# Conditioned layer-norm attention block with a capacity-limited top-8 mixture of experts

A Trainium2 kernel in raw Bass, and a series of changes to it. Each change is traced through the code, then its result is given.

The kernel runs attention over `B` batches and then a mixture of `E` experts, with raw semaphores ordering every engine. In a joined round `it` before the last, the tensor engine finishes attention for batch `it - 1`, computes the twelve `scores_for_max` chunks of batch `it`, and prepares the projections of batch `it + 1`. The chunks rotate through `bank[4]` to `bank[6]`. Each raises `p_s1`, and the vector engine's `maxima` answers with `v_max` so that the bank can be used again. `split_maxima` turns the row maxima into two bf16 parts for the softmax, and `picks` and `slots` route the tokens of the earlier batch to the experts' slots.

## The inputs

The reference program's inputs, by name, type and shape:

~~~text
L0_attn_x: float32 [4, 256, 256]
L0_attn_Wq: float32 [256, 256]
L0_attn_bq: float32 [256]
L0_attn_Wk: float32 [256, 256]
L0_attn_bk: float32 [256]
L0_attn_Wv: float32 [256, 256]
L0_attn_bv: float32 [256]
L0_attn_Wo: float32 [256, 256]
L0_attn_bo: float32 [256]
L0_ffn_router_weight: float32 [64, 256]
L0_ffn_gate_up_proj: float32 [64, 256, 192]
L0_ffn_down_proj: float32 [64, 96, 256]
L0_c: float32 [4, 256]
L0_wmod: float32 [256, 1536]
~~~

## The kernel

This version passes the check below. Parts that the changes do not touch are left out, as marked.

~~~python
import concourse.bass as bass
from concourse import mybir
from contextlib import ExitStack
def adaln_moe_program(nc, x, wqkvT, bias, woT, routerT, gate_up, down, cond, wmod,
                      rope, consts, token_ids, token_row, out):
    FP32, BF16, FP16 = mybir.dt.float32, mybir.dt.bfloat16, mybir.dt.float16
    I32, U32, FP32R = mybir.dt.int32, mybir.dt.uint32, mybir.dt.float32r
    ACT, ALU, AX = mybir.ActivationFunctionType, mybir.AluOpType, mybir.AxisListType
    B, S, H = x.shape
    P = 128
    TPB = S // P
    HC = H // P
    NH = 16
    D = H // NH
    E, _, GU = gate_up.shape
    I = GU // 2
    K = 8
    CAP = 128
    TOK = B * S
    SLOTS = E * CAP
    ROW = H + 4
    NACC = 3
    RING = 16
    SPREAD = tuple(range(8, 58, 7))
    OWN = SPREAD + tuple(range(E - 4, E))
    ADDED = tuple(e for e in range(E) if e not in OWN)
    NADD = len(ADDED)
    NPICK = len(OWN)
    NSPREAD = len(SPREAD)
    QUARTER = TOK // 4
    LOW_BITS = 12
    CUTS = 4
    ACCROWS = TOK + CAP
    EW = HC * (GU + 1) + H
    EARLY = 32
    GRP = 8
    SCALE = 1.0 / float(D) ** 0.5
    EPS = 1e-5
    FAR = -3.0e38
    BIGSLOT = 2 * SLOTS
    NEG = 2 * NH
    BEHIND = (6, 7)
    SCATTERED = K * (B * TPB - 1) - len(BEHIND)
    slot_rows = nc.dram_tensor("slot_rows", [SLOTS, ROW], FP32, kind="Internal").ap()
    sums = [nc.dram_tensor(f"sum{a}", [ACCROWS, H], FP32, kind="Internal").ap() for a in range(NACC)]
    mod_dram = nc.dram_tensor("mod_rows", [B, 2 * H], FP32, kind="Internal").ap()
    ctx = ExitStack()
    with ctx:
        def sb(name, shape, dt=FP32):
            return ctx.enter_context(nc.sbuf_tensor(name, shape, dt))
        def sem(name):
            return ctx.enter_context(nc.semaphore(name))
# ... lines 53 to 63 left out
        NXE = 8
# ... lines 65 to 91 left out
        SC = TPB * S - P
# ... lines 93 to 111 left out
        rope1 = scratch([TPB, 2 * H])
        q_split = scratch([TPB, NH, 4, D], FP16)
        k_split = scratch([TPB, NH, 4, D], FP16)
        wqkv_sb = scratch([HC, 3 * H])
        AFTER_PV = 5
        AFTER_O = 8
        AFTER_RESIDUAL = 11
        AFTER_QK = 19
        ANYTIME = 28
        at = EARLY * EW + 3 * 512 + TPB * NH * 32
        before = region(arena, at, at + NH * S // 4)
        bias_p = before([3, P], BF16, parts=4 * H // P)
        at += NH * S // 4 + 512
        before = region(arena, at, at + TPB * H)
        bias_f = before([2, P], parts=4 * H // P)
        at += TPB * H + 2 * HC * S + HC * H + 3 * H
        before = region(arena, at, at + 2 * 4 * SC)
        wmod_sb = before([HC, 6 * H])
        early = region(stage, 0, stage.shape[1])
        rope_sb = sb("rope_sb", [P, TPB, 2, D])
        kz = sb("kz", [P, NH, S], FP16)
        kz_part = [kz[:, 2 * n:2 * n + 2, :].bitcast(FP32).rearrange("p a d -> p (a d)") for n in range(8)]
        ye_ring = [ye_more[:, n, :] for n in range(5)] + kz_part[4:8] + kz_part[0:4]
        ye_ring += [rows[:, t, 0:H] for t in range(TPB)] + [zero_row[:, 0:H]]
        sent = early([2, TPB, ROW])
        sent_idx = early([2, TPB, K], U32)
        rows2 = early([TPB, ROW])
        slot_idx2 = early([TPB, K], U32)
        ident16 = early([P], FP16)
        identb = early([P], BF16)
        maskb = early([P], BF16)
        maskTb = early([P], BF16)
        prefixb = early([P], BF16)
        onesb = sb("onesb", [P, P], BF16)[:, :]
        pickb = early([NH, P], BF16)
        ones3 = early([P], BF16, parts=3)
        bias3 = early([4 * H], BF16, parts=3)
        condT = sb("condT", [P, 4, HC, B])
        modT = sb("modT", [P, 4, B])
        modT2 = sb("modT2", [P, 4, B])
        stats = sb("stats", [P, B * TPB, 6])
        mv1 = sb("mv1", [P, B * TPB, 2])
        neg_mean = sb("neg_mean", [P, B * TPB])
        dump = h2T
        rs1 = sb("rs1", [P, 4, B * TPB])
        mv2 = sb("mv2", [P, TPB, 2])
        rs2 = sb("rs2", [P, 4, TPB])
        rmax = sb("rmax", [P, TPB, NH])
        negr = early([TPB, NH])
        neg2 = early([TPB, 2, NH], BF16)
        negT = early([TPB + 1, P], BF16)
        rden = sb("rden", [P, TPB, NH])
        logit = early([TPB, E])
        logit_rep = early([TPB, E])
        top8 = sb("top8", [P, TPB, K])
        exp8 = sb("exp8", [P, TPB, K])
        sum8 = sb("sum8", [P, TPB])
        sel = early([TPB, E], BF16)
        seen = early([TPB + 1, E], BF16)
        code = early([2, TPB, E])
        code8 = sb("code8", [P, TPB, K])
        slot_idx = sb("slot_idx", [P, TPB, K], U32)
        bank = [ctx.enter_context(nc.psum_tensor(f"bank{i}", [P, 512], FP32)) for i in range(8)]
        bank16 = [b[:, :].bitcast(FP16) for b in bank]
# ... lines 176 to 221 left out
        a_kT = sem("kT_ready")
        p_s1 = sem("scores_for_max")
        v_max = sem("max_taken")
        v_neg = sem("neg_max_split")
# ... lines 226 to 295 left out
        def picked(n, c0, c1):
            return own[n][:, c0:c1]
        def own_high(n):
            return own[n][:, TOK:TOK + H]
        def own_low(n):
            return own[n][:, TOK + H:TOK + 2 * H]
        def sum_of(i):
            return i % NACC
        def adds_before(i, a):
            return sum(1 for n in range(i) if sum_of(n) == a)
        fold_order = sorted(range(NACC), key=lambda a: max(i for i in range(NADD) if sum_of(i) == a))
        whole = fold_order[0]
        def late_bank(b, t):
            return bank[b + t][:, 0:H] if b == B - 1 else bank[b][:, t * H:(t + 1) * H]
        ALL = range(TPB)
        chunks = [(g, 0, 4, 0) for g in range(4)] + [(g, i0, 2, 1) for g in range(4) for i0 in (0, 2)]
        def back_bank(what, alt):
            return bank[{"attT": (6, 3), "o": (7, 1, 0), "h2T": (0, 2), "router": (7, 1)}[what][alt]]
        def probs_last(n):
            return last_probs[:, n % 3, :]
        def tiles(ts):
            return slice(ts[0], ts[-1] + 1)
        def own_rows(b):
            return isinstance(b, int) and b == B - 2
        def rows_of(b):
            return rows2 if own_rows(b) else rows
        def slots_of(b):
            return slot_idx2 if own_rows(b) else slot_idx
        def wait_rows_free(eng, b):
            eng.wait_ge(g_free, (1, 2, 1, 3)[b] if isinstance(b, int) else b + 1)
        def router_column(k, e0, e1):
            c = k * (GU + 1) + GU
            return expert_w[:, e0:e1, c:c + 1]
        def router_entries(k, e0, e1):
            return router_sb[:, k, e0:e1].rearrange("p (e o) -> p e o", o=1)
        r2 = rope2.rearrange("p (t h) -> p t h", t=TPB)
        def rope_part(t, n):
            return (rope1[:, t, n * H:(n + 1) * H].rearrange("p (h o d) -> p h o d", h=NH, o=1)
                    .broadcast_to([P, NH, 2, D]))
# ... lines 335 to 337 left out
            def link(ins):
                n[0] += 1
                ins.then_inc(chain, 1)
                eng.wait_ge(chain, n[0])
            def clear():
                eng.sem_clear(chain)
                n[0] = 0
            return link, clear
        @block.sync
        def _(sp):
# ... lines 348 to 414 left out
            def load_eight(i):
                for j in range(GRP):
                    load_slots(i, j, False)
            for e in range(GRP, 6 * GRP):
# ... lines 419 to 421 left out
                if e in token_behind:
                    c = token_behind[e]
                    sp.dma_start(token_sb[:, c:c + QUARTER],
                                 token_row[:, c:c + QUARTER].broadcast_to([P, QUARTER])).then_inc(s_tr, 16)
            with sp.Fori(6, E // GRP) as i:
                load_eight(i)
# ... lines 428 to 438 left out
        def _(pool):
# ... lines 440 to 519 left out
            def scatter(b):
# ... lines 521 to 529 left out
                for t in range(TPB):
                    pool.wait_ge(v_slot, TPB * b + t + 1)
                    for k in range(K):
# ... lines 533 to 536 left out
                        pool.indirect_dma_start(
                            slot_rows, bass.IndirectOffsetOnAxis(ap=idx[:, t, k:k + 1], axis=0),
                            src[:, t, :], None, bounds_check=last_slot,
                            oob_is_err=False).then_inc(g_scat, 16)
                        if b < B - 2 and (t, k) == (0, 0):
                            fresh_rows((1, B - 1)[b]).then_inc(g_free, 1)
            def scatter_last(t, k, signal):
# ... lines 544 to 551 left out
            for k in range(K):
                if k not in BEHIND:
                    scatter_last(0, k, g_scat)
            pool.wait_ge(a_rows, B + 1)
# ... lines 556 to 573 left out
        def _(act):
# ... lines 575 to 584 left out
            def front(it):
                act.wait_ge(p_xnT, it + 1)
                for k in range(HC):
                    nc.scalar.activation(h1T[:, k, :], bank[3][:, k * S:(k + 1) * S], ACT.Identity,
                                         bias=modT[:, k, bass.ts(it, 1)], scale=modT[:, 2 + k, bass.ts(it, 1)]).then_inc(a_h1T, 1)
            def high(it, t):
                act.wait_ge(v_rope, TPB * it + t + 1)
                nc.scalar.activation(q_split[:, t, :, 0:2, :], rope_part(t, 0), ACT.Copy).then_inc(a_hi, 1)
                nc.scalar.activation(k_split[:, t, :, 0::2, :], rope_part(t, 1), ACT.Copy).then_inc(a_hi, 1)
            def softmax(b, it):
                n = 0
                for g in range(4):
                    if g >= 2:
                        act.wait_ge(p_pv, 4 * b + g - 1)
                    for part in range(3):
                        act.wait_ge(p_s2, 12 * b + n + 1)
                        dst = probT[:, g % 2, part * 512:(part + 1) * 512]
                        nc.scalar.activation(dst, bank[4 + n % 3][:, :], ACT.Exp, scale=SCALE).then_inc(a_exp, 1)
                        n += 1
                    if it is not None and g in (1, 2):
                        high(it, g - 1)
                    if g >= 2:
                        half = g - 2
                        act.wait_ge(p_pv, 4 * b + 2 * half + 2)
                        nc.scalar.activation(att_sb[:, half, :], bank[7][:, :], ACT.Copy).then_inc(a_att, 1)
            def v_copy(it):
                act.wait_ge(p_v, TPB * (it + 1))
                nc.scalar.activation(v_aug[:, :, :, 0:D], bank[3][:, :].rearrange("p (t h d) -> p t h d", t=TPB, h=NH),
                                     ACT.Copy).then_inc(a_vaug, 1)
            def k_copy(it, t):
                act.wait_ge(p_qkT, 4 * it + 2 * t + 2)
                src = bank16[(0, 3)[t]].rearrange("p (g q) -> p g q", q=P)
                for half in range(2):
                    r = slice(64 * half, 64 * half + 64)
                    nc.scalar.activation(kz[r, half::2, t * P:(t + 1) * P], src[r, :, :], ACT.Copy).then_inc(a_kT, 1)
            def att_copy(ts, n, alt):
# ... lines 621 to 654 left out
            def statistics(n0, n1):
                for n in range(n0, n1):
                    link(nc.scalar.activation(dump[:, n % TPB, :], x_sb[:, n, :], ACT.Identity, scale=1.0 / H,
                                              accum_out=mv1[:, n, 0:1]))
                link(nc.scalar.activation(neg_mean[:, n0:n1], mv1[:, n0:n1, 0], ACT.Copy, scale=-1.0 / float(H) ** 0.5))
                for n in range(n0, n1):
                    last = nc.scalar.activation(dump[:, n % TPB, :], x_sb[:, n, :], ACT.Square, scale=1.0 / float(H) ** 0.5,
                                                bias=neg_mean[:, n:n + 1], accum_out=mv1[:, n, 1:2])
                    if n < n1 - 1:
                        link(last)
                last.then_inc(a_stat, 1)
# ... lines 666 to 772 left out
            def high_of_own(n):
                act.wait_ge(v_cut, n + 1)
                nc.scalar.activation(own_high(n), own_cut[:, n % CUTS, :], ACT.Copy).then_inc(a_high, 1)
            for s in range(E + 3):
                expert_steps(s // GRP, s % GRP, s < GRP, s >= E)
# ... lines 778 to 782 left out
        def _(pe):
# ... lines 784 to 809 left out
            def front(it):
                if not isinstance(it, int) or it > 0:
                    pe.wait_ge(a_kT, 2 * TPB * it)
                pe.wait_ge(v_xn, it + 1)
                for t in range(TPB):
                    for k in range(HC):
                        last = nc.tensor.transpose(bank[3][:, k * S + t * P:k * S + (t + 1) * P],
                                                   xn[:, t, k * P:(k + 1) * P], ident)
                last.then_inc(p_xnT, 1)
            def qkv(it, t, what=(0, 1)):
                pe.wait_ge(a_h1T, HC * (it + 1))
                for n in what:
                    dst, c0, c1 = ((bank[1 + t][:, :], 0, 2 * H), (bank[3][:, t * H:(t + 1) * H], 2 * H, 3 * H))[n]
                    for k in range(HC):
                        mm(dst, h1T[:, k, t * P:(t + 1) * P], wqkv_sb[:, k, c0:c1], start=k == 0, stop=False)
                    if isinstance(it, int) and it == 0 and t == 0:
                        pe.wait_ge(s_b3, 48)
                    mm(dst, ones3, bias3[:, c0:c1], start=False, stop=True).then_inc((p_qkv, p_v)[n], 1)
            def split_transposes(it, t):
                pe.wait_ge(v_split, TPB * it + t + 1)
                if t == 1:
                    pe.wait_ge(a_vaug, it + 1)
                for src, bk in ((q_split, (1, 2)[t]), (k_split, (0, 3)[t])):
                    flat = src[:, t, :, :, :].rearrange("p h a c -> p (h a c)")
                    for g in range(NH // 2):
                        last = nc.tensor.transpose(bank16[bk][:, g * P:(g + 1) * P], flat[:, g * P:(g + 1) * P], ident16)
                    last.then_inc(p_qkT, 1)
            def scores_for_max(it, n0, n1, b):
                for n in range(n0, n1):
                    g, i0, nh, qt = chunks[n]
                    if n in (0, 4):
                        pe.wait_ge(v_qT, TPB * it + qt + 1)
                        pe.wait_ge(a_kT, 2 * (TPB * it + qt + 1))
                    heads = groups[g][i0:i0 + nh]
                    bk = bank[4 + n % 3]
                    if n >= 3:
                        pe.wait_ge(v_max, 12 * it + n - 2)
                    w = (qt + 1) * P
                    view = bk[:, 0:len(heads) * w].rearrange("p (h k) -> p h k", k=w)
                    mm(view[:, :, w - P:w], identb, maskb[:, None, :].broadcast_to([P, len(heads), P]),
                       start=True, stop=False, skip_group_check=True)
                    for i, h in enumerate(heads):
                        last = mm(view[:, i, :], qT[:, h // 2, qt * P:(qt + 1) * P], kz[:, h, 0:w],
                                  start=False, stop=i == len(heads) - 1, skip_group_check=True)
                    last.then_inc(p_s1, 1)
            def neg_transposes(it):
                pe.wait_ge(v_neg, it + 1)
                if not isinstance(it, int) or it > 0:
                    pe.wait_ge(a_rows, it)
# ... lines 859 to 904 left out
            def att_transposes(b):
                pe.wait_ge(a_att, 2 * b + 2)
                for t in range(TPB):
                    for g in range(4):
                        last = nc.tensor.transpose(bank[4 + t][:, g * P:(g + 1) * P],
                                                   att_sb[:, g // 2, (g % 2) * S + t * P:(g % 2) * S + (t + 1) * P], ident)
                    last.then_inc(p_attq, 1)
            def out_transposes(b, ts, alt):
                for t in ts:
                    pe.wait_ge(v_att, TPB * b + t + 1)
                    for k in range(HC):
                        last = nc.tensor.transpose(back_bank("attT", alt)[:, k * S + t * P:k * S + (t + 1) * P],
                                                   att_tok[:, t, k * P:(k + 1) * P], ident)
                last.then_inc(p_attT, 1)
            def o_proj(ts, n, alt, signal=p_o):
                pe.wait_ge(a_attT, n)
                for t in ts:
                    dst = back_bank("o", alt)[:, t * H:(t + 1) * H]
                    for k in range(HC):
                        mm(dst, attT[:, k, t * P:(t + 1) * P], wo_sb[:, k, :], start=k == 0, stop=False)
                    last = mm(dst, ones3, bias3[:, 3 * H:4 * H], start=False, stop=True)
                last.then_inc(signal, 1)
            def h2_transposes(b, ts, n, alt):
                for t in ts:
                    pe.wait_ge(a_xn2, TPB * b + t + 1)
                    for k in range(HC):
                        last = nc.tensor.transpose(back_bank("h2T", alt)[:, k * S + t * P:k * S + (t + 1) * P],
                                                   r2[:, t, k * P:(k + 1) * P], ident)
                last.then_inc(p_h2T, 1)
            def rows_transposes(ts, alt):
                for t in ts:
                    for k in range(HC):
                        last = nc.tensor.transpose(back_bank("h2T", alt)[:, t * H + k * P:t * H + (k + 1) * P],
                                                   h2T[:, k, t * P:(t + 1) * P], ident)
                last.then_inc(p_rows, 1)
            def router(ts, n, alt):
                pe.wait_ge(a_h2T, HC * n)
                for t in ts:
                    for k in range(HC):
                        last = mm(back_bank("router", alt)[:, t * E:(t + 1) * E], h2T[:, k, t * P:(t + 1) * P],
                                  router_sb[:, k, :], start=k == 0, stop=k == HC - 1)
                last.then_inc(p_log, 1)
            def ranks(ts, n, alt):
                pe.wait_ge(v_sel, n)
                for t in ts:
                    dst = back_bank("router", alt)[:, 256 + t * E:256 + (t + 1) * E]
                    mm(dst, prefixb, sel[:, t, :], start=True, stop=False)
                    last = mm(dst, onesb, seen[:, t, :], start=False, stop=True)
                last.then_inc(p_cum, 1)
            def one_round(it):
                b = it - 1
                attend(b)
                split_transposes(it, 0)
                att_transposes(b)
                split_transposes(it, 1)
                out_transposes(b, ALL, 0)
                scores_for_max(it, 0, 2, b)
                o_proj((0,), it, 2, p_o_front)
                o_proj((1,), it, 0)
                front(it + 1)
                scores_for_max(it, 2, 5, b)
                qkv(it + 1, 0, (0,))
                scores_for_max(it, 5, 6, b)
                qkv(it + 1, 0, (1,))
                scores_for_max(it, 6, 7, b)
                h2_transposes(b, ALL, it, 0)
                scores_for_max(it, 7, 9, b)
                router(ALL, it, 0)
                rows_transposes(ALL, 0)
                scores_for_max(it, 9, 11, b)
                qkv(it + 1, 1, (0,))
                ranks(ALL, it, 0)
                scores_for_max(it, 11, 12, b)
                qkv(it + 1, 1, (1,))
                neg_transposes(it)
            def last_scores(n):
                g, t, kt = (n, 0, 0) if n < 4 else ((n - 4) // 2, 1, n % 2)
                if 2 <= n < 4:
                    pe.wait_ge(a_exp, 12 * (B - 1) + n - 1)
                elif n >= 7:
                    pe.wait_ge(a_exp, 12 * (B - 1) + n - 2)
                view = bank[1 + n % 2 if n < 4 else 4 + n % 3][:, :].rearrange("p (h q) -> p h q", q=P)
                for i, h in enumerate(groups[g]):
                    mm(view[:, i, :], kz[:, h, kt * P:(kt + 1) * P], qT[:, h // 2, t * P:(t + 1) * P],
                       start=i == 0, stop=False, skip_group_check=True)
                    if t == kt and i == 0:
                        corner(view, 4)
                    last = mm(view[:, i, :], pickb[:, h, :], negT[:, t + kt, :],
# ... lines 993 to 1008 left out
            def last_neg_transposes(t):
                pe.wait_ge(v_neg, B + t)
                if t == 1:
                    pe.wait_ge(a_rows, B - 1)
                nc.tensor.transpose(bankb[(3, 0)[t]][0:NEG, t * P:(t + 1) * P],
                                    neg2[:, t, :, :].rearrange("p c h -> p (c h)"), identb).then_inc(p_negT, 1)
            def last_round():
                it, b = B - 1, B - 2
# ... lines 1017 to 1020 left out
                out_transposes(b, ALL, 0)
                scores_for_max(it, 0, 2, b)
                o_proj((0,), it, 0, p_o_front)
                o_proj((1,), it, 1)
                scores_for_max(it, 2, 5, b)
                keep_warm(6)
                scores_for_max(it, 5, 7, b)
                h2_transposes(b, ALL, it, 0)
                scores_for_max(it, 7, 8, b)
                last_neg_transposes(0)
                router(ALL, it, 0)
                scores_for_max(it, 8, 9, b)
                pe.wait_ge(a_negT, TPB * (B - 1) + 1)
                last_scores(0)
                last_scores(1)
                rows_transposes(ALL, 0)
                scores_for_max(it, 9, 10, b)
                ranks(ALL, it, 0)
                last_scores(2)
# ... lines 1040 to 1192 left out
        def _(dve):
            link, clear = linker(dve, vch)
            V = nc.vector
            V.memset(onesb, 1.0).then_inc(v_ones, 1)
            dve.wait_ge(a_tanh, 1)
            link(V.scalar_tensor_tensor(condT[:, 2, :, :], condT[:, 1, :, :], 1.0, condT[:, 0, :, :], ALU.add, ALU.mult))
            V.tensor_scalar(condT[:, 3, :, :], condT[:, 2, :, :], 0.5, None, ALU.mult).then_inc(v_silu, 1)
            def statistics(n0, n1):
                for n in range(n0, n1):
                    link(V.bn_stats(stats[:, n, :], x_sb[:, n, :]))
                for n in range(n0, n1):
                    link(V.bn_aggr(mv1[:, n, :], stats[:, n, :]))
                V.tensor_scalar(rs1[:, 0, n0:n1], mv1[:, n0:n1, 1], EPS, None, ALU.add).then_inc(v_var1, 1)
# ... lines 1206 to 1213 left out
            def modulation_front():
                dve.wait_ge(p_modT, 1)
                modv = bank[4][:, 0:4 * B].rearrange("p (n b) -> p n b", b=B)
                link(V.tensor_copy(modT[:, 0:2, :], modv[:, 0:2, :]))
                V.tensor_scalar(modT[:, 2:4, :], modv[:, 2:4, :], 1.0, None, ALU.add).then_inc(v_modT, 1)
            def modulation_columns():
# ... lines 1220 to 1224 left out
                link(V.tensor_copy(g, bank[7][:, 0:B * 2 * HC].rearrange("p (n b) -> p b n", b=B)))
                link(V.tensor_scalar(mod_t[:, 0, :, :], g, 0.0, 2.0, ALU.is_ge, ALU.mult))
                link(V.tensor_scalar(mod_t[:, 0, :, :], mod_t[:, 0, :, :], 1.0, None, ALU.subtract))
                link(V.scalar_tensor_tensor(mod_t[:, 1, :, :], g, -1.0, g, ALU.mult, ALU.max))
                V.scalar_tensor_tensor(g, mod_t[:, 1, :, :], 0.25, mod_t[:, 0, :, :], ALU.max,
                                       ALU.mult).then_inc(v_mod, 1)
            def normalise(it):
                for t in range(TPB):
                    n = TPB * it + t
                    ins = V.tensor_scalar(xn[:, t, :], x_sb[:, n, :], mv1[:, n, 0:1], rs1[:, 3, bass.ts(n, 1)],
                                          ALU.subtract, ALU.mult)
                    if t == TPB - 1:
                        ins.then_inc(v_xn, 1)
                    else:
                        link(ins)
            def rope_tile(it, t):
                dve.wait_ge(p_qkv, TPB * it + t + 1)
                qk = bank[1 + t][:, :]
                pairs = qk.rearrange("p (m i two) -> p m i two", i=D // 2, two=2)
                r2 = rope2.rearrange("p (m i two) -> p m i two", i=D // 2, two=2)
                heads = 2 * NH
                cos = rope_sb[:, t, 0, None, :].broadcast_to([P, heads, D])
                sin = rope_sb[:, t, 1, :].rearrange("p (i two) -> p i two", two=2)
                link(V.tensor_tensor(rope1[:, t, :].rearrange("p (m d) -> p m d", d=D),
                                     qk.rearrange("p (m d) -> p m d", d=D), cos, ALU.mult))
                for o in range(2):
                    link(V.tensor_tensor(r2[:, :, :, o], pairs[:, :, :, 1 - o],
                                         sin[:, None, :, o].broadcast_to([P, heads, D // 2]), ALU.mult))
                V.tensor_tensor(rope1[:, t, :], rope1[:, t, :], rope2, ALU.add).then_inc(v_rope, 1)
                dve.wait_ge(v_rope, TPB * it + t + 1)
            def low(it, t):
                dve.wait_ge(a_hi, 2 * (TPB * it + t + 1))
                link(V.tensor_tensor(q_split[:, t, :, 2:4, :], rope_part(t, 0), q_split[:, t, :, 0:2, :], ALU.subtract))
                V.tensor_tensor(k_split[:, t, :, 1::2, :], rope_part(t, 1), k_split[:, t, :, 0::2, :],
                                ALU.subtract).then_inc(v_split, 1)
            def q_copy(it, t):
                dve.wait_ge(p_qkT, 4 * it + 2 * t + 1)
                src = bank16[(1, 2)[t]].rearrange("p (g q) -> p g q", q=P)
                V.tensor_copy(qT[:, :, t * P:(t + 1) * P], src).then_inc(v_qT, 1)
            def maxima(it, n0, n1):
                for n in range(n0, n1):
                    g, i0, nh, qt = chunks[n]
                    par, half = g // 2, g % 2
                    dve.wait_ge(p_s1, 12 * it + n + 1)
                    w = (qt + 1) * P
                    src = bank[4 + n % 3][:, 0:nh * w].rearrange("p (h k) -> p h k", k=w)
                    h0 = par + 8 * half + 2 * i0
                    V.tensor_reduce(rmax[:, qt, h0:h0 + 2 * nh - 1:2], src, AX.X, ALU.max).then_inc(v_max, 1)
            def split_maxima(it, ts=range(TPB)):
                dve.wait_ge(v_max, 12 * it + (12 if ts[-1] else 4))
                a = slice(ts[0], ts[-1] + 1)
                link(V.tensor_scalar(negr[:, a, :], rmax[:, a, :], -1.0, None, ALU.mult))
                link(V.tensor_copy(neg2[:, a, 0, :], negr[:, a, :]))
                V.tensor_tensor(neg2[:, a, 1, :], negr[:, a, :], neg2[:, a, 0, :], ALU.subtract).then_inc(v_neg, 1)
            def attention_out(b, ts, banks):
                for t in ts:
                    dve.wait_ge(p_attq, TPB * b + t + 1)
                    src = bank[banks[t]][:, :].rearrange("p (m c) -> p m c", c=32)
                    link(V.reciprocal(rden[:, t, :], src[:, :, D]))
                    dst = att_tok[:, t, :].rearrange("p (m par d) -> p par m d", par=2, d=D)
                    V.tensor_tensor(dst, src[:, :, 0:D].rearrange("p (par m) d -> p par m d", par=2),
                                    rden[:, t, :].rearrange("p (par m o) -> p par m o", par=2, o=1).broadcast_to([P, 2, NH // 2, D]),
                                    ALU.mult).then_inc(v_att, 1)
            def residual(b, ts, n, alt):
                dve.wait_ge(p_o, n)
                dve.wait_ge(s_mb, 48)
                for_all = tiles(ts)
                xb = x_sb[:, bass.ds(TPB * b + ts[0], len(ts)), :]
                link(V.tensor_tensor(r2[:, for_all, :], back_bank("o", alt)[:, :].rearrange("p (t h) -> p t h", t=TPB)[:, for_all, :],
                                     mrow(b, ts), ALU.mult))
                link(V.tensor_tensor(xb, xb, r2[:, for_all, :], ALU.add))
                for t in ts:
# ... lines 1297 to 1300 left out
            def residual_by_tile(b, n, banks):
                dve.wait_ge(s_mb, 48)
                for t, done in ((0, p_o_front), (1, p_o)):
                    dve.wait_ge(done, n)
                    xt = x_sb[:, bass.ds(TPB * b + t, 1), :]
                    rt = r2[:, t:t + 1, :]
                    ot = back_bank("o", banks[t])[:, t * H:(t + 1) * H].rearrange("p (t h) -> p t h", t=1)
                    link(V.tensor_tensor(rt, ot, gaB[:, bass.ds(b, 1), :], ALU.mult))
                    link(V.tensor_tensor(xt, xt, rt, ALU.add))
                    link(V.bn_stats(stats[:, t, :], x_sb[:, TPB * b + t, :]))
                for t in ALL:
                    link(V.bn_aggr(mv2[:, t, :], stats[:, t, :]))
                V.tensor_scalar(rs2[:, 0, :], mv2[:, :, 1], EPS, None, ALU.add).then_inc(v_x2, 1)
            def finish_rstd(ts, n):
                a = tiles(ts)
                dve.wait_ge(a_rs2, n)
                refine(rs2[:, :, a])
                V.scalar_tensor_tensor(rs2[:, 1, a], mv2[:, a, 0], -1.0, rs2[:, 3, a], ALU.mult, ALU.mult).then_inc(v_nm, 1)
            def picks(b, ts, n, alt):
                a = tiles(ts)
                wait_rows_free(dve, b)
                dve.wait_ge(p_log, n)
                lg = back_bank("router", alt)[:, 0:TPB * E].rearrange("p (t e) -> p t e", t=TPB)
                if not isinstance(n, int):
                    link(V.tensor_copy(logit[:, a, :], lg[:, a, :]))
                    lg = logit
                for t in ts:
                    link(V.max(top8[:, t, :], lg[:, t, :]))
                for t in ts:
                    link(V.match_replace(logit_rep[:, t, :], top8[:, t, :], lg[:, t, :], FAR))
                last = V.tensor_tensor(sel[:, a, :], lg[:, a, :], logit_rep[:, a, :], ALU.not_equal)
                if len(ts) == TPB:
                    link(last)
                    last = V.tensor_tensor(seen[:, 1, :], seen[:, 0, :], sel[:, 0, :], ALU.add)
                last.then_inc(v_sel, 1)
                V.tensor_scalar(rows_of(b)[:, a, H:H + 1], top8[:, a, 0:1], -1.0, None, ALU.mult).then_inc(v_top, 1)
                dve.wait_ge(v_sel, n)
                if ts == (0,):
                    link(V.tensor_tensor(seen[:, 1, :], seen[:, 0, :], sel[:, 0, :], ALU.add))
                base = cst[:, None, 4 * P + NH:4 * P + NH + E].broadcast_to([P, len(ts), E])
                link(V.tensor_tensor(code[:, 1, a, :], sel[:, a, :], base, ALU.mult))
            def slots(b, ts, n, alt):
                a = tiles(ts)
                dve.wait_ge(p_cum, n)
                rank = back_bank("router", alt)[:, 256:256 + TPB * E].rearrange("p (t e) -> p t e", t=TPB)[:, a, :]
                link(V.scalar_tensor_tensor(code[:, 0, a, :], rank, -1.0, code[:, 1, a, :], ALU.mult, ALU.add))
                V.scalar_tensor_tensor(code[:, 0, a, :], rank, float(CAP), code[:, 0, a, :], ALU.is_le, ALU.mult).then_inc(v_rank, 1)
                dve.wait_ge(v_rank, n + 1)
                if len(ts) == TPB:
                    link(V.tensor_tensor(seen[:, 0, :], seen[:, TPB - 1, :], sel[:, TPB - 1, :], ALU.add))
                for t in ts:
                    link(V.max(code8[:, t, :], code[:, 0, t, :]))
                dve.wait_ge(a_sum, TPB * b + ts[-1] + 1)
                link(V.reciprocal(rows_of(b)[:, a, H + 1], sum8[:, a]))
                for t in ts:
                    V.tensor_scalar(slots_of(b)[:, t, :], code8[:, t, :], -1.0, float(BIGSLOT), ALU.mult, ALU.add).then_inc(v_slot, 1)
            def n_chain():
                return chain_count[0]
            chain_count = [0]
            plain_link, plain_clear = link, clear
            def link(ins):
                chain_count[0] += 1
                plain_link(ins)
            def clear():
                chain_count[0] = 0
                plain_clear()
            def mrow(b, ts):
                ga = last_ga if isinstance(b, int) and b == B - 1 else gaB[:, bass.ts(b, 1), :]
                return ga.broadcast_to([P, len(ts), H])
            normalise(0)
            modulation_front()
            V.memset(seen[:, :, :], 0.0).then_inc(v_rank, 1)
            dve.wait_ge(v_rank, 1)
            dve.wait_ge(s_x, 16)
            statistics(TPB, 2 * TPB)
            dve.wait_ge(s_c, 16)
            dve.wait_ge(s_rt, 32)
            rope_tile(0, 0)
            rope_tile(0, 1)
            low(0, 0)
            low(0, 1)
            q_copy(0, 0)
            dve.wait_ge(a_rs1, 2)
            refine(rs1[:, :, TPB:2 * TPB])
            normalise(1)
            q_copy(0, 1)
            maxima(0, 0, 4)
            modulation_columns()
            dve.wait_ge(a_stat, 2)
            V.tensor_scalar(rs1[:, 0, 2 * TPB:], mv1[:, 2 * TPB:, 1], EPS, None, ALU.add).then_inc(v_var1, 1)
            maxima(0, 4, 12)
            split_maxima(0)
            dve.wait_ge(a_rs1, 3)
            refine(rs1[:, :, 2 * TPB:])
            def one_round(it):
                b = it - 1
                rope_tile(it, 0)
                rope_tile(it, 1)
                low(it, 0)
                low(it, 1)
                normalise(it + 1)
                q_copy(it, 0)
                attention_out(b, ALL, (4, 5))
                q_copy(it, 1)
                maxima(it, 0, 2)
                residual_by_tile(b, it, (2, 0))
                maxima(it, 2, 3)
                finish_rstd(ALL, it)
                maxima(it, 3, 9)
                picks(b, ALL, it, 0)
                maxima(it, 9, 12)
                split_maxima(it)
                slots(b, ALL, it, 0)
            def last_joined_round():
                it, b = B - 1, B - 2
                rope_tile(it, 0)
                rope_tile(it, 1)
                low(it, 0)
                low(it, 1)
                q_copy(it, 0)
                attention_out(b, ALL, (4, 5))
                q_copy(it, 1)
                maxima(it, 0, 2)
                residual_by_tile(b, it, (0, 1))
                maxima(it, 2, 3)
                finish_rstd(ALL, it)
                maxima(it, 3, 4)
                split_maxima(it, (0,))
                maxima(it, 4, 7)
                picks(b, ALL, it, 0)
                slots(b, ALL, it, 0)
                maxima(it, 7, 12)
                split_maxima(it, (1,))
            with dve.Fori(1, B - 1) as it:
# ... lines 1435 to 1451 left out
            def expert_steps(s):
                j, first, last_ = s % GRP, s < GRP, s >= E
                if not last_:
                    dve.wait_ge(xe_ld[j], 16 * (s // GRP) + 16)
                    V.tensor_copy(meta[:, 0:3, s:s + 1],
                                  xe[:, j, H:H + 3].rearrange("p (c o) -> p c o", o=1)).then_inc(v_meta, 1)
                if not (first and j < 1) and not (last_ and j > 0):
                    q = (j - 1) % GRP
                    gu = bank[2 + q % 2]
                    dve.wait_ge(a_w, s)
                    if not (first and j < 3):
                        dve.wait_ge(p_hidT, s - 2)
                    link(V.scalar_tensor_tensor(hid0[:, q % 2, :], tanhg[:, q % 2, :], 1.0, gu[:, 0:I], ALU.add, ALU.mult))
                    V.scalar_tensor_tensor(hid[:, q % 2, :], hid0[:, q % 2, :], 0.5, gu[:, I:GU],
                                           ALU.mult, ALU.mult).then_inc(v_hid, 1)
                if not (first and j < 3):
                    e, q = s - 3, (j - 3) % GRP
                    dve.wait_ge(p_ye, e + 1)
                    dve.wait_ge(a_w, e + 1)
                    if e in OWN:
                        dst = own_ye[:, OWN.index(e) % CUTS, :]
                    else:
                        i = ADDED.index(e)
                        dst = ye_ring[i % RING]
                        if i >= RING:
                            a = sum_of(i - RING)
                            dve.wait_ge(added[a], 16 * adds_before(i - RING + 1, a))
                    V.tensor_scalar(dst, bank[6 + q % 2][:, 0:H], gatew[:, q:q + 1], meta[:, 1, e:e + 1],
                                    ALU.mult, ALU.mult).then_inc(v_ye, 1)
            def token_of_slot(n):
                e = OWN[n]
                dve.wait_ge(v_meta, e + 1)
                link(V.tensor_copy(token_f[:, n:n + 1], meta[:, 2, e:e + 1].bitcast(I32)))
            def pick_tokens(n, c0, c1):
                if n == 0:
                    dve.wait_ge(s_tr, 64)
                V.tensor_scalar(picked(n, c0, c1), token_sb[:, c0:c1], token_f[:, n:n + 1], None,
                                ALU.is_equal).then_inc(v_pick, (c1 - c0) // QUARTER)
            def cut_of_own(n):
                dve.wait_ge(v_ye, OWN[n] + 1)
                if n >= CUTS:
                    dve.wait_ge(a_high, n - CUTS + 1)
                V.tensor_tensor(own_cut[:, n % CUTS, :].bitcast(I32), own_ye[:, n % CUTS, :].bitcast(I32),
                                mask.broadcast_to([P, H]), ALU.bitwise_and).then_inc(v_cut, 1)
            def low_of_own(n):
                dve.wait_ge(v_cut, n + 1)
                V.tensor_tensor(own_low(n), own_ye[:, n % CUTS, :], own_cut[:, n % CUTS, :],
                                ALU.subtract).then_inc(v_low, 1)
            link(V.memset(mask, -(1 << LOW_BITS)))
            for s in range(E + 3):
                if s < E and s % RING == 0:
                    clear()
                expert_steps(s)
                for n, e in enumerate(SPREAD):
                    if s == e + 1:
                        token_of_slot(n)
                    elif s == e + 4:
                        cut_of_own(n)
                    elif s == e + 5:
                        low_of_own(n)
                    for c, later in enumerate((2, 6, 7, 8) if n < NSPREAD - 1 else (2, 3, 6, 7)):
# ... lines 1513 to 1526 left out
            def out_rows(b):
                return x_sb[:, TPB * b:TPB * b + TPB, :]
            def gated(b):
                s0 = part[:, whole, b, :, :]
                link(V.tensor_tensor(s0, s0, gbB[:, b:b + 1, :].broadcast_to([P, TPB, H]), ALU.mult))
                return V.tensor_tensor(out_rows(b), out_rows(b), s0, ALU.add)
            def gated_late(b):
                dve.wait_ge(p_late, b + 1)
                for t in range(TPB):
                    link(V.tensor_tensor(late_t[:, t, :], late_bank(b, t), gbB[:, b, :], ALU.mult))
                return V.tensor_tensor(out_rows(b), out_rows(b), late_t[:, :, :], ALU.add)
            a0, a1, a2 = fold_order
# ... lines 1539 to 1552 left out
def kernel(**inputs):
# ... lines 1554 to 1558 left out
    B, S, H = a["attn_x"].shape
    D, P, E, CAP = 16, 128, a["ffn_router_weight"].shape[0], 128
# ... lines 1561 to 1594 left out
    args = [nc.dram_tensor(f"in_{n}", v.shape, mybir.dt.from_np(v.dtype), kind="ExternalInput").ap()
            for n, v in arrays.items()]
    args.append(nc.dram_tensor("out_y", (B, S, H), mybir.dt.float32, kind="ExternalOutput").ap())
# ... lines 1598 to 1601 left out
~~~

## The check

Each version is built for the chip and then run in the instruction-level simulator with its race detector on. The run must end, and the outputs must be finite and agree with the reference within bounds. A version can fail by a data race (a PSUM bank conflict among them), a semaphore race, a deadlock, NaN or inf, wrong values, a read of memory that it has not written, or a refusal by the build. The simulator fills memory that was never written with NaN and refuses most reads of bytes that still belong to an earlier tile.

## Change 1, to the kernel above

This one passes the check and is taken as given; later changes start from it.

~~~diff
--- before.py
+++ after.py
@@ -157,7 +157,6 @@
         mv2 = sb("mv2", [P, TPB, 2])
         rs2 = sb("rs2", [P, 4, TPB])
         rmax = sb("rmax", [P, TPB, NH])
-        negr = early([TPB, NH])
         neg2 = early([TPB, 2, NH], BF16)
         negT = early([TPB + 1, P], BF16)
         rden = sb("rden", [P, TPB, NH])
@@ -601,8 +600,10 @@
                         dst = probT[:, g % 2, part * 512:(part + 1) * 512]
                         nc.scalar.activation(dst, bank[4 + n % 3][:, :], ACT.Exp, scale=SCALE).then_inc(a_exp, 1)
                         n += 1
-                    if it is not None and g in (1, 2):
-                        high(it, g - 1)
+                    if g == 1:
+                        high(it, 0)
+                    elif g == 3:
+                        high(it, 1)
                     if g >= 2:
                         half = g - 2
                         act.wait_ge(p_pv, 4 * b + 2 * half + 2)
@@ -968,10 +969,10 @@
                 qkv(it + 1, 0, (1,))
                 scores_for_max(it, 6, 7, b)
                 h2_transposes(b, ALL, it, 0)
-                scores_for_max(it, 7, 9, b)
+                scores_for_max(it, 7, 10, b)
                 router(ALL, it, 0)
                 rows_transposes(ALL, 0)
-                scores_for_max(it, 9, 11, b)
+                scores_for_max(it, 10, 11, b)
                 qkv(it + 1, 1, (0,))
                 ranks(ALL, it, 0)
                 scores_for_max(it, 11, 12, b)
@@ -1273,9 +1274,9 @@
             def split_maxima(it, ts=range(TPB)):
                 dve.wait_ge(v_max, 12 * it + (12 if ts[-1] else 4))
                 a = slice(ts[0], ts[-1] + 1)
-                link(V.tensor_scalar(negr[:, a, :], rmax[:, a, :], -1.0, None, ALU.mult))
-                link(V.tensor_copy(neg2[:, a, 0, :], negr[:, a, :]))
-                V.tensor_tensor(neg2[:, a, 1, :], negr[:, a, :], neg2[:, a, 0, :], ALU.subtract).then_inc(v_neg, 1)
+                link(V.tensor_scalar(neg2[:, a, 0, :], rmax[:, a, :], -1.0, None, ALU.mult))
+                V.scalar_tensor_tensor(neg2[:, a, 1, :], rmax[:, a, :], -1.0, neg2[:, a, 0, :],
+                                       ALU.mult, ALU.subtract).then_inc(v_neg, 1)
             def attention_out(b, ts, banks):
                 for t in ts:
                     dve.wait_ge(p_attq, TPB * b + t + 1)
@@ -1397,18 +1398,18 @@
                 rope_tile(it, 0)
                 rope_tile(it, 1)
                 low(it, 0)
+                normalise(it + 1)
                 low(it, 1)
-                normalise(it + 1)
                 q_copy(it, 0)
                 attention_out(b, ALL, (4, 5))
                 q_copy(it, 1)
-                maxima(it, 0, 2)
+                maxima(it, 0, 3)
                 residual_by_tile(b, it, (2, 0))
-                maxima(it, 2, 3)
+                maxima(it, 3, 4)
                 finish_rstd(ALL, it)
-                maxima(it, 3, 9)
+                maxima(it, 4, 10)
                 picks(b, ALL, it, 0)
-                maxima(it, 9, 12)
+                maxima(it, 10, 12)
                 split_maxima(it)
                 slots(b, ALL, it, 0)
             def last_joined_round():
~~~

## Change 2, on top of change 1

~~~diff
--- before.py
+++ after.py
@@ -1403,11 +1403,11 @@
                 q_copy(it, 0)
                 attention_out(b, ALL, (4, 5))
                 q_copy(it, 1)
-                maxima(it, 0, 3)
+                maxima(it, 0, 2)
                 residual_by_tile(b, it, (2, 0))
-                maxima(it, 3, 4)
+                maxima(it, 2, 3)
                 finish_rstd(ALL, it)
-                maxima(it, 4, 10)
+                maxima(it, 3, 10)
                 picks(b, ALL, it, 0)
                 maxima(it, 10, 12)
                 split_maxima(it)
~~~

The change moves two steps of `maxima` in the vector engine's `one_round`, chunk 2 to after `residual_by_tile` and chunk 3 to after `finish_rstd`. Two things are to be checked: whether every `v_max` count that `scores_for_max` awaits comes without needing later tensor-engine work, and whether the `maxima` calls still cover all twelve chunks once, in order, before `split_maxima` reads `rmax`.

Chunks 3 and 4 of `scores_for_max` wait for `v_max` at `12 * it + 1` and `12 * it + 2`, both given by `maxima(it, 0, 2)`. The two `o_proj` calls stand before chunk 2 on the tensor queue, so `residual_by_tile` gets `p_o_front` and `p_o` without any further maximum. Chunk 2 has no `v_max` wait; `maxima(it, 2, 3)` then raises the third count, which chunk 5 needs. Chunk 6 needs the fourth, behind `finish_rstd`. That call waits for `a_rs2`, which follows the `v_x2` already raised by `residual_by_tile`. The tensor work ahead of chunk 6 asks `v_max` for no more than three counts of the round, and `h2_transposes`, which uses the new statistics, comes after chunk 6. No circle forms; the kernel above, which passes, has the same vector order from chunk 0 to chunk 3 and the same tensor order up to chunk 6.

The ranges are 0 to 2, 2 to 3, 3 to 10 and 10 to 12, twelve chunks in order. Chunk 2 stays in `bank[6]` until reduced, since chunk 5, the next user, waits for `12 * it + 3`; chunk 3 in `bank[4]` is guarded likewise by chunk 6. `split_maxima` waits for `12 * it + 12`, so `rmax` is complete.

Verdict: it passes the check.

Result: the version passed the check.

## Change 3, on top of change 1

~~~diff
--- before.py
+++ after.py
@@ -959,11 +959,11 @@
                 att_transposes(b)
                 split_transposes(it, 1)
                 out_transposes(b, ALL, 0)
-                scores_for_max(it, 0, 2, b)
+                scores_for_max(it, 0, 3, b)
                 o_proj((0,), it, 2, p_o_front)
                 o_proj((1,), it, 0)
                 front(it + 1)
-                scores_for_max(it, 2, 5, b)
+                scores_for_max(it, 3, 5, b)
                 qkv(it + 1, 0, (0,))
                 scores_for_max(it, 5, 6, b)
                 qkv(it + 1, 0, (1,))
~~~

The change issues chunk 2 of `scores_for_max` in the tensor engine's `one_round` before the two `o_proj` calls and `front(it + 1)`, instead of after them. Two things are to be checked: whether the `attT` transposes in `bank[6]` have been copied out before chunk 2 writes that bank, and whether `maxima(it, 0, 3)` and `residual_by_tile` still get their `p_s1`, `p_o_front` and `p_o` counts without a cycle.

`out_transposes(b, ALL, 0)` writes `back_bank("attT", 0)`, which is `bank[6]`, and raises `p_attT`. The scalar engine then copies that bank into `attT`, and the tensor engine learns of it through `pe.wait_ge(a_attT, n)` at the head of `o_proj`. Chunk 2 uses `bank[4 + n % 3]`, again `bank[6]`. It is neither chunk 0 nor 4, so it skips the `v_qT` and `a_kT` waits, and `n >= 3` is false, so it skips `v_max`. Chunk 0's `a_kT` wait asks for no later copy than `k_copy(it, 0)`, which `split_transposes(it, 0)` makes ready before the `attT` transposes. Issued ahead of both `o_proj` calls, chunk 2 starts after the transposes with no wait for the copy.

The counts at the other place hold: chunk 2 raises `p_s1` to `12 * it + 3` earlier, and `o_proj` still raises `p_o_front` and `p_o` without needing the vector engine's maxima.

Chunk 2 is `(2, 0, 4, 0)`: four heads of 128 columns, the whole bank, on all partitions. Its matmuls and the scalar engine's read of `bank[6]` are unordered. The Trainium skill's page "PSUM — Partial Sum Buffer" makes this a collision on silicon, and the copy can also receive scores instead of `attT`.

Verdict: it fails with a data race.

Result: the version failed with a data race.

~~~text
PsumBankConflict: PSUM bank conflict (core 0): Activation READ(bank6) and the earlier PE WRITE(bank6) both use PSUM bank 6, partitions 0-31, and nothing orders them: the earlier instruction is PE instruction #314 and engine Activation is only synchronized with PE instructions through #299. Two engines may not access one 2048-byte PSUM bank within the same 32-partition quadrant at the same time, reads included and whether or not their bytes overlap (here partitions 0-127 on PE and 0-127 on Activation): the bank is one single-ported RAM per partition and the hardware does not arbitrate. On trn2 the NEFF runs to completion and NRT reports TRAINIUM_NC_ERROR_TYPE_PSUM_COLLISION (NRT_EXEC_COMPLETED_WITH_ERR, code 1004), a colliding read can return corrupted data and a colliding Activation or DVE write is mostly dropped; measured for every pairing of a PE write, an Activation read or write and a DVE read or write in one block, clean across quadrants and across banks. Order the two with a semaphore wait, or put them on different banks. (neuron-cc's scheduler fences such pairs, in a pass concourse does not run; Tile serializes the accesses to each PSUM bank.)
[cut]
~~~

## Change 4, on top of change 1

~~~diff
--- before.py
+++ after.py
@@ -963,7 +963,7 @@
                 o_proj((0,), it, 2, p_o_front)
                 o_proj((1,), it, 0)
                 front(it + 1)
-                scores_for_max(it, 2, 5, b)
+                scores_for_max(it, 3, 5, b)
                 qkv(it + 1, 0, (0,))
                 scores_for_max(it, 5, 6, b)
                 qkv(it + 1, 0, (1,))
~~~

The change starts the second `scores_for_max` call in the tensor engine's `one_round` at chunk 3 instead of chunk 2, leaving the calls around it as they are. Two things are to be checked: whether `p_s1` reaches every count that `maxima` waits for in a round, and whether each chunk that `maxima` reduces into `rmax` has its scores written to its bank in that round.

Each chunk raises `p_s1` by one, and `maxima` waits for `12 * it + n + 1`, which counts on twelve per round. At `it` = 1 the count enters at 12. The tensor queue now issues chunks 0, 1, 3, 4 and so on to 11, eleven in all, so every count from chunk 3 on is one lower than its index implies, and the round ends at 23.

Chunk 2 has no scores in `bank[6]`; `maxima` for n = 2 passes at 15, raised by chunk 3, and reduces the old `attT` transposes. That is a second fault, but the round stops before `split_maxima` uses the value. The lag is survived for a while: n = 9 waits for 22, which chunk 10 gives after `router`, and n = 10 waits for 23, which chunk 11 gives.

Then n = 11 waits for 24. The tensor engine has only `qkv(it + 1, 1, (1,))` left before `neg_transposes(it)`, which waits for `v_neg` at 2. `split_maxima(0)` gave 1; the next increment stands behind n = 11 on the vector queue. Each engine waits for the other.

Verdict: it deadlocks.

Result: the version deadlocked.

~~~text
DeadlockException: Deadlock detected!
simulate(): machine quiescent with 17 timeline(s) still parked — deadlock:
  core 0 I-1081: parked on SemWait { wait: SyncWait { sync_type: semaphore, id: 153, ant_name: Some("neg_max_T"), wait_mode: sem_ge_reg, wait_value: None, wait_reg: Some("Activation_tmp_981") }, receive_overhead_ns: 8 }
  core 0 I-1082: parked on DeviceAcquire { device: Engine { engine: Activation, component: WAIT_STAGE }, role: OTHER, parts: DeviceParts { mask: 65535, mode: 0 } }
  core 0 I-1083: parked on DeviceAcquire { device: Engine { engine: Activation, component: WAIT_STAGE }, role: OTHER, parts: DeviceParts { mask: 65535, mode: 0 } }
[cut]
~~~
